# Masked cross-attention, causal self-attention and expert feed-forward in one kernel

A Trainium2 kernel in raw Bass, and a series of changes to it. Each change is traced through the code, then its result is given.

Each engine runs its own instruction stream, and named semaphores order the streams. Queries and context are split into high and low fp16 parts. In the opening the tensor engine alternates query pieces with "max units", each writing 1024 score columns to `MB` or `OB`; the vector engine reduces them to one maximum per head, and the scalar engine issues a small DMA that puts the resulting shift into row 0 of that head's slot in `qh`. The main loop runs 64 pairs of context tiles: `qk` fills the two score areas `SC`, the scalar engine exponentiates them, the vector engine forms the low part, and `av` accumulates in `OB` for eight heads at a time while `head_unit` computes maxima nine heads ahead. `sums_ready` tells the tensor engine that `OB` may be started again and the sync engine that a group of `osum` is written, after which the output projection, self-attention and feed-forward follow.

## The inputs

The reference program's inputs, by name, type and shape:

~~~text
x: float32 [4, 128, 128]
ctx_1024: float32 [4, 2048, 128]
mask_BxS2_bf1: bool [4, 2048]
L0_xattn_ln1_s: float32 [128]
L0_xattn_ln1_b: float32 [128]
L0_xattn_lnc_s: float32 [128]
L0_xattn_lnc_b: float32 [128]
L0_xattn_Wq: float32 [128, 1024]
L0_xattn_Wkv: float32 [128, 2048]
L0_xattn_null_kv: float32 [2, 64]
L0_xattn_Wo: float32 [1024, 128]
L0_xattn_lno_s: float32 [128]
L0_xattn_lno_b: float32 [128]
L0_attn_Wq: float32 [128, 128]
L0_attn_bq: float32 [128]
L0_attn_Wk: float32 [128, 128]
L0_attn_bk: float32 [128]
L0_attn_Wv: float32 [128, 128]
L0_attn_bv: float32 [128]
L0_attn_Wo: float32 [128, 128]
L0_attn_norm_w: float32 [8]
L0_ffn_ln_g: float32 [128]
L0_ffn_ln_b: float32 [128]
L0_ffn_attn_w: float32 [128, 128]
L0_ffn_attn_b: float32 [128]
L0_ffn_gate_w: float32 [128, 8]
L0_ffn_w1: float32 [8, 128, 512]
L0_ffn_b1: float32 [8, 512]
L0_ffn_w2: float32 [8, 512, 128]
L0_ffn_b2: float32 [8, 128]
L0_ffn_next_w: float32 [128, 128]
L0_ffn_next_b: float32 [128]
~~~

## The kernel

This version passes the check below. Parts that the changes do not touch are left out, as marked.

~~~python
from contextlib import ExitStack
import numpy as np
import concourse.bass as bass
from concourse import mybir
ALU = mybir.AluOpType
ACT = mybir.ActivationFunctionType
AX_X = mybir.AxisListType.X
F32 = mybir.dt.float32
F16 = mybir.dt.float16
U8 = mybir.dt.uint8
P = 128
B = 4
NCTX = 2048
JT = NCTX // P
NT = B * JT
H, DH = 16, 64
HT = H * DH // P
GH = 8
NG = B * H // GH
GW = GH * P
NHEADS = B * H
PAIRS = NG * JT // 2
AHEAD = 9
LATE = NHEADS - AHEAD
SHIFT = 60000.0
QSCALE = H ** -0.5
H2, D2 = 16, 8
E, FF = 8, 512
FT = FF // P
TE = 32
WSCALE = 64.0
W = B * P
(V_LN1S, V_LN1B, V_LNCS, V_LNCB, V_G, V_B, V_AB, V_NK, V_NV, V_B1) = range(10)
V_B2 = V_B1 + E * FT
NVEC = V_B2 + E
R_BQKV, R_NEXTB, R_LNOS, R_LNOB, R_NW = 0, 3 * P, 4 * P, 5 * P, 6 * P
NROW = R_NW + D2
M_AW, M_NEXT, M_ATTN = 0, 4, 5
def build(nc, x, ctx_in, mask, Wq, Wkv, Wo, w1, w2, vectors, spread, squares, rope, out):
    with ExitStack() as ctx:
        def sb(name, shape, dt=F32):
            return ctx.enter_context(nc.sbuf_tensor(name, shape, dt))
        sems = {}
        def S(name):
            if name not in sems:
                sems[name] = ctx.enter_context(nc.semaphore(name))
            return sems[name]
# ... lines 48 to 127 left out
        ps = ctx.enter_context(nc.psum_tensor("ps", [P, 8, 512], F32))
        psf = ps[:, :, :].rearrange("p a n -> p (a n)")
        SC = [psf[:, 0:GW], psf[:, GW:2 * GW]]
        OB = psf[:, 2 * GW:3 * GW]
        MB = psf[:, 3 * GW:4 * GW]
# ... lines 133 to 163 left out
        hgl = arena[2][:, 1024:2048].bitcast(F16)
        hb = ql[:, :].bitcast(F32)[:, 0:2048]
        hg = ql[:, :].bitcast(F32)[:, 2048:4096]
        yT = arena[0][:, 0:512]
        fo = arena[0][:, 512:1024].rearrange("p (b n) -> p b n", b=B)
        fg = arena[0][:, 1024:1536].rearrange("p (b n) -> p b n", b=B)
        fin = arena[0][:, 1536:2048].rearrange("p (b n) -> p b n", b=B)
        ST_BANK = [4, 5, 5, 7]
        def by_parity(banks):
            return banks.rearrange("p (o j n) -> p o j n", o=2, n=P)
        def head_order(cols):
            return cols.rearrange("p (j o n) -> p o j n", o=2, n=P)
        UNITS = 2 * AHEAD
        QP = H // 2
        pieces = [("Q", k) for k in range(QP)] + [("W", 0), ("W", 1), ("C", 0)]
        opening = pieces[0:2]
        for unit in range(UNITS):
            opening.append(("u", unit))
            if unit % 2 and unit // 2 + 2 < len(pieces):
                opening.append(pieces[unit // 2 + 2])
        opening += pieces[UNITS // 2 + 2:]
        def of_pair(flat, k):
            return flat.rearrange("p (b h n) -> p h b n", b=B, h=H)[:, 2 * k:2 * k + 2]
        def heads_first(banks):
            return banks.rearrange("p (h b n) -> p h b n", h=2, b=B)
        block = ctx.enter_context(nc.Block())
        T, V, A, G = nc.tensor, nc.vector, nc.scalar, nc.gpsimd
        @block.sync
        def _(sp):
            sp.dma_start(vrow, vectors).then_inc(S("vec_in"), 16)
            sp.dma_start(mrow8[:, :], mask.rearrange("b (t p) -> (b t) p", p=P)).then_inc(S("mask_in"), 16)
            sp.dma_start(cx[:, 0:JT // 2, :],
                         ctx_in[0, 0:NCTX // 2].rearrange("(t p) d -> p t d", p=P)).then_inc(S("ctx_in0"), 16)
            sp.dma_start(cx[:, JT // 2:JT, :],
                         ctx_in[0, NCTX // 2:].rearrange("(t p) d -> p t d", p=P)).then_inc(S("ctx_in0"), 16)
            sp.dma_start(aw_in, squares[M_AW:M_NEXT].rearrange("k p n -> p k n")).then_inc(S("aw_in"), 16)
# ... lines 200 to 203 left out
            def rotate(b):
                for n, (dst, src) in enumerate(((cTh, ch), (cTl, cl))):
                    if b == 0:
                        sp.wait_ge(S("lo_split0" if n else "hi_split0"), 1)
                        if n == 0:
                            sp.wait_ge(S("hi_act"), 1)
                    if 2 * b + n:
                        sp.wait_ge(S("cT_ready"), 16 * (2 * b + n))
                    sp.dma_start_transpose(
                        dst[:, b * JT:(b + 1) * JT, :],
                        src[:, b * JT:(b + 1) * JT, :].rearrange("p t d -> p (t d)")).then_inc(S("cT_ready"), 16)
# ... lines 215 to 232 left out
            for g in range(NG - 1):
                sp.wait_ge(S("sums_ready"), g + 2)
                if g == 6:
                    sp.wait_ge(S("den_in"), 16 * 6 * GH)
                with sp.Fori(g * GH, (g + 1) * GH) as h:
                    sp.dma_start(den[:, bass.ds(h, 1)], osum[0:1, bass.ds(h * P, P)]).then_inc(S("den_in"), 16)
# ... lines 239 to 243 left out
        def _(gp):
            n = [0]
            def step(ins):
                n[0] += 1
                ins.then_inc(S("gp_step"), 1)
                gp.wait_ge(S("gp_step"), n[0])
            step(G.memset(ident[:, :], 0.0))
            step(G.affine_select(out=ident[:, :], in_=ident[:, :], compare_op=ALU.not_equal, fill=1.0,
                                 base=0, pattern=[[-1, P]], channel_multiplier=1))
            step(G.tensor_copy(dmat[:, :], ident[:, :]))
            G.memset(dmat[0:1, 1:P], -1.0).then_inc(S("consts"), 1)
            step(G.memset(causal[:, :], 1.0))
            G.affine_select(out=causal[:, :], in_=causal[:, :], compare_op=ALU.is_ge, fill=0.0,
                            base=0, pattern=[[1, P]], channel_multiplier=-1).then_inc(S("causal"), 1)
            G.memset(wvo[:, :, P:P + 1], 0.0).then_inc(S("wvo_zero"), 1)
            gp.wait_ge(S("wvo_zero"), 1)
            G.memset(wvo[0:1, :, P:P + 1], 1.0).then_inc(S("wvo_pick"), 1)
            step(G.memset(mhalf[:, :], -0.5))
            gp.wait_ge(S("mask_col"), 1)
            gp.wait_ge(S("hi_split0"), 1)
            gp.wait_ge(S("hi_act"), 1)
            x0 = cx[:, 0:JT, :]
            G.tensor_tensor(x0, x0, mv[:, :, 0:1].to_broadcast([P, JT, P]), ALU.subtract).then_inc(S("centred0"), 1)
            for k in range(QP):
                gp.wait_ge(S("q32_ready"), k + 1)
                gp.wait_ge(S("qh_ready"), k + 1)
                for j in range(2):
                    last = G.tensor_tensor(of_pair(ql[:, :], k)[:, j], heads_first(p32[:, k % 2, :])[:, j],
                                           of_pair(qh[:, :], k)[:, j], ALU.subtract)
                last.then_inc(S("ql_ready"), 1)
            gp.wait_ge(S("wo_in"), 16)
            step(G.tensor_tensor(wo_sum[:, :, :], wo[:, 0:4, :], wo[:, 4:8, :], ALU.add))
            step(G.tensor_tensor(wo_sum[:, 0:2, :], wo_sum[:, 0:2, :], wo_sum[:, 2:4, :], ALU.add))
            G.tensor_tensor(wo_sum[:, 0, :], wo_sum[:, 0, :], wo_sum[:, 1, :], ALU.add).then_inc(S("wo_summed"), 1)
            for b in range(1, B):
                def fold(t):
                    w = P // 4
                    while w >= 1:
                        step(G.tensor_tensor(t[:, :, 0:w], t[:, :, 0:w], t[:, :, w:2 * w], ALU.add))
                        w //= 2
                gp.wait_ge(S(f"ctx_in{b}"), 16)
                xt = cx[:, b * JT:(b + 1) * JT, :]
                cht = ch[:, b * JT:(b + 1) * JT, :]
                clt = cl[:, b * JT:(b + 1) * JT, :]
                mt_b = mcol[:, b * JT:(b + 1) * JT]
                step(G.tensor_tensor(gp_sum, xt[:, :, 0:DH], xt[:, :, DH:P], ALU.add))
                fold(gp_sum)
                negmu = gp_col[:, 0, :]
                step(G.tensor_scalar(negmu, gp_sum[:, :, 0], -1.0 / P, 0.0, op0=ALU.mult, op1=ALU.add))
                step(G.tensor_tensor(xt, xt, negmu.unsqueeze(2).to_broadcast([P, JT, P]), ALU.add))
                step(G.tensor_tensor(gp_sq, xt, xt, ALU.mult))
                step(G.tensor_tensor(gp_sum, gp_sq[:, :, 0:DH], gp_sq[:, :, DH:P], ALU.add))
# ... lines 296 to 302 left out
                step(G.memset(clt[:, :, 0:1], 0.0))
                G.tensor_copy(cht[:, :, 0:1], mt_b.unsqueeze(2)).then_inc(S("c_split"), 1)
            gp.wait_ge(S("c_split"), B - 1)
            gp.wait_ge(S("g_mm"), QP)
            gp.wait_ge(S("wvo_mm"), 2)
            gp.wait_ge(S("c0_mm"), 1)
            for k in range(4):
                gp.wait_ge(S("w_in"), 16 * (k + 1))
                half = slice(4 * (k % 2), 4 * (k % 2) + 4)
                hi, lo = ((w1h, w1l) if k < 2 else (w2h, w2l))
                hi, lo = (w[:, half].rearrange("p e t n -> p (e t n)") for w in (hi, lo))
                step(G.tensor_scalar(w_stage, w_stage, WSCALE, 0.0, op0=ALU.mult, op1=ALU.add))
                step(G.tensor_copy(hi, w_stage))
                G.tensor_tensor(lo, w_stage, hi, ALU.subtract).then_inc(S("w_split"), 1)
            gp.wait_ge(S("sums_ready"), 7)
            G.memset(vz, 0.0).then_inc(S("vz_clear"), 1)
            G.memset(lateh[:, 0, :].bitcast(F32), 0.0).then_inc(S("st_clear"), 1)
            G.tensor_copy(ident16, ident[:, :]).then_inc(S("ident16"), 1)
            def sum_heads(n, b, heads, first):
                gp.wait_ge(S("zs_read"), n)
                w = heads // 2
                while w > 1:
                    step(G.tensor_tensor(zs[b % 2][:, first:first + w], zs[b % 2][:, first:first + w],
                                         zs[b % 2][:, first + w:first + 2 * w], ALU.add))
                    w //= 2
                step(G.tensor_tensor(y3[:, b, :], zs[b % 2][:, first], zs[b % 2][:, first + 1], ALU.add))
                G.tensor_tensor(y3[:, b, :], y3[:, b, :], c0[:, :], ALU.add).then_inc(S("y_gp"), 1)
            def rsqrt(name, s_, dst, src, scale, e, w):
                gp.wait_ge(S(name + "_var"), s_ + 1)
                step(G.tensor_scalar(dst, src, scale, e, op0=ALU.mult, op1=ALU.add))
                G.tensor_tensor(dst, dst, mhalf[:, 0:w], ALU.pow).then_inc(S(name + "_rs"), 1)
            def norm_rs(name, s_, e):
                rsqrt(name, s_, rs2[:, 2 * s_:2 * s_ + 2], mv2[:, 2 * s_:2 * s_ + 2, 1], 1.0, e, 2)
            def cross_part(s_):
                gp.wait_ge(S("rope_ready"), 1)
                gp.wait_ge(S("qkv_ready"), s_ + 1)
                c3 = cross.rearrange("p (m d) -> p m d", d=D2)
                q3 = qk[:, s_ * 512:(s_ + 1) * 512].rearrange("p (m d) -> p m d", d=D2)
                for k in range(2):
                    G.tensor_tensor(c3[:, :, k::2], q3[:, :, 1 - k::2],
                                    sinw[:, k::2].unsqueeze(1).to_broadcast([P, DH, 4]), ALU.mult).then_inc(S("cross"), 1)
            def causal_cut(hb_):
                gp.wait_ge(S("squared"), hb_ + 1)
                pv = patt[:, hb_ % 4, :].rearrange("p (h q) -> p h q", h=GH)
                G.affine_select(out=pv, in_=pv, compare_op=ALU.is_ge, fill=0.0, base=0,
                                pattern=[[0, GH], [1, P]], channel_multiplier=-1).then_inc(S("cut_gp"), 1)
            sum_heads(4, 0, H, 0)
            sum_heads(8, 1, H, 0)
            norm_rs("y", 0, 1e-6)
            norm_rs("x1", 0, 1e-5)
            sum_heads(12, 2, H, 0)
            sum_heads(14, 3, GH, 0)
            cross_part(0)
            norm_rs("y", 1, 1e-6)
            causal_cut(0)
            norm_rs("x1", 1, 1e-5)
            causal_cut(1)
            causal_cut(2)
            cross_part(1)
            causal_cut(3)
            causal_cut(5)
            causal_cut(7)
        @block.scalar
        def _(act):
            act.dma_start(x_sb[:, :, :], x.rearrange("b t d -> t b d")).then_inc(S("x_in"), 16)
            act.dma_start(wq, Wq).then_inc(S("wq_in"), 16)
            act.dma_start(wkv, Wkv).then_inc(S("wkv_in"), 16)
            act.dma_start(wo, Wo.rearrange("(t p) n -> p t n", p=P)).then_inc(S("wo_in"), 16)
            def root(name, dst, src, e, scale=1.0):
                act.wait_ge(S(name + "_var"), 1)
                A.activation(dst, src, ACT.Sqrt, bias=eps[:, e:e + 1], scale=scale).then_inc(S(name + "_sd"), 1)
            root("x", sd2[:, :], mv2[:, :, 1], 3, 1.0 + 1e-6)
            act.wait_ge(S("wqT_mm"), 1)
            A.activation(wqT, OB.rearrange("p (t n) -> p t n", t=HT), ACT.Copy).then_inc(S("wqT_ready"), 1)
            act.wait_ge(S("xnT_mm"), 1)
            A.activation(xnT, ps[:, 6, :], ACT.Identity, bias=col[:, V_LN1B:V_LN1B + 1],
# ... lines 379 to 385 left out
            for t in range(JT // 2):
                last = A.activation(ch[:, t, 1:P], cx[:, t, 1:P], ACT.Identity, bias=nmr[:, t:t + 1], scale=rmask[:, t:t + 1])
            last.then_inc(S("hi_act"), 1)
            act.wait_ge(S("absorb_mm"), 1)
            even = by_parity(psf[:, 2 * GW:4 * GW])[:, 0]
            A.activation(absorb.rearrange("p (j o) d -> p o j d", o=2)[:, 0, :, 1:P], even[:, :, 1:P], ACT.Copy).then_inc(S("absorb_even"), 1)
            A.activation(nullm[:, :].rearrange("p (j o) -> p o j", o=2)[:, 0], even[:, :, 0], ACT.Copy).then_inc(S("absorb_even"), 1)
            def queries_hi(k):
                act.wait_ge(S("g_mm"), k + 1)
                A.activation(of_pair(qh[:, :], k), heads_first(SC[k % 2]), ACT.Identity,
                             bias=qbias[:, 0:1]).then_inc(S("qh_ready"), 1)
                if k >= 2:
                    act.wait_ge(S("ql_ready"), k - 1)
                A.activation(p32[:, k % 2, :], SC[k % 2], ACT.Identity, bias=qbias[:, 0:1]).then_inc(S("q32_ready"), 1)
            def row_to_slot(h):
                act.wait_ge(S("m_ready"), h + 1)
                if not (isinstance(h, int) and h == 0):
                    act.wait_ge(S("row_ready"), h * 16)
                act.dma_start(qh[0:1, bass.ds(h * P, P)], mall[:, bass.ds(h, 1)]).then_inc(S("row_ready"), 16)
            for what, k in opening:
                if what == "Q":
                    queries_hi(k)
                elif what == "W":
                    act.wait_ge(S("wvo_mm"), k + 1)
                    A.activation(wvo[:, k * GH:(k + 1) * GH, 0:P].rearrange("p (j o) n -> p o j n", o=2),
                                 by_parity(SC[k]), ACT.Copy).then_inc(S("wvo_ready"), 1)
                elif what == "C":
                    act.wait_ge(S("c0_mm"), 1)
                    A.activation(c0[:, :], ps[:, 0, 0:P], ACT.Copy).then_inc(S("c0_ready"), 1)
                    A.activation(awT[:, :], ps[:, 1, :], ACT.Copy).then_inc(S("c0_ready"), 1)
                elif k % 2 and k >= 3:
                    row_to_slot(k // 2 - 1)
            def exps(s2, pr, with_row=False):
                act.wait_ge(S("qk"), pr * 2 + (s2 + 1))
                if not (isinstance(pr, int) and pr == 0):
                    act.wait_ge(S("pl_ready"), pr * 2 + (s2 - 1))
                A.activation(p32[:, s2, :], SC[s2], ACT.Exp).then_inc(S("p32_ready"), 1)
                if with_row:
                    row_to_slot(pr + (AHEAD - 1))
                if not (isinstance(pr, int) and pr == 0):
                    act.wait_ge(S("av"), pr * 2 + (s2 - 1))
                A.activation(ph[:, s2, :], SC[s2], ACT.Exp).then_inc(S("ph_ready"), 1)
            exps(0, 0, True)
            exps(1, 0)
            with act.Fori(1, LATE) as pr:
                exps(0, pr, True)
                exps(1, pr)
            exps(0, LATE, True)
            act.wait_ge(S("null_arg"), 1)
            A.activation(pnull[:, :], pnull[:, :], ACT.Exp).then_inc(S("pnull"), 1)
            exps(1, LATE)
            def tokens_T(s_, bank):
                act.wait_ge(S("uT_mm"), s_ + 1)
                A.activation(uT[:, s_ * 2 * P:(s_ + 1) * 2 * P], ps[:, bank, 0:2 * P], ACT.Copy).then_inc(S("uT_ready"), 1)
            def squares_of(s_):
                act.wait_ge(S("qkv_ready"), s_ + 1)
                A.activation(qk_sq, qk[:, s_ * 512:(s_ + 1) * 512], ACT.Square).then_inc(S("qk_squared"), 1)
            def root_rms(s_):
                act.wait_ge(S("rms_var"), s_ + 1)
                v = rms[:, s_ * DH:(s_ + 1) * DH]
                A.activation(v, v, ACT.Sqrt, bias=eps[:, 2:3], scale=1.0 / D2).then_inc(S("rms_sd"), 1)
            def second_copies(s_):
                act.wait_ge(S("st_hi"), s_ + 1)
                b2 = slice(2 * s_, 2 * s_ + 2)
                A.activation(st[:, b2, 0, :, 2 * D2:3 * D2], st[:, b2, 0, :, 0:D2], ACT.Copy).then_inc(S("st_copy"), 1)
                A.activation(st[:, b2, 1, :, D2:2 * D2], st[:, b2, 1, :, 0:D2], ACT.Copy).then_inc(S("st_copy"), 1)
            def parts_T(b):
                act.wait_ge(S("stT_mm"), b + 1)
                A.activation(stT[:, b].rearrange("p s g n -> p (s g n)"), ps[:, ST_BANK[b], :].bitcast(F16),
                             ACT.Copy).then_inc(S(f"stT{b}"), 1)
            def values(s_):
                act.wait_ge(S("val_ready"), s_ + 1)
                act.wait_ge(S("vz_clear"), 1)
                vz5 = vz.rearrange("p (b g x) -> p b g x", b=B, g=4)
                v5 = val.rearrange("p (b g j d) -> p b g j d", b=B, g=4, d=D2)
                for k in range(4):
                    A.activation(vz5[:, 2 * s_:2 * s_ + 2, :, k * (32 + D2):k * (32 + D2) + D2],
                                 v5[:, 2 * s_:2 * s_ + 2, :, k, :], ACT.Copy).then_inc(S("vz_ready"), 1)
            def square_pattern(hb_):
                act.wait_ge(S("s2_mm"), hb_ + 1)
                if hb_ >= 4:
                    act.wait_ge(S("z_mm"), hb_ - 3)
                A.activation(patt[:, hb_ % 4, :], SC[hb_ % 2], ACT.Square, scale=wm[:, 2:3]).then_inc(S("squared"), 1)
# ... lines 469 to 474 left out
            act.wait_ge(S("av"), NG * JT)
            A.activation(osum[:, (NG - 1) * GW + GW // 2:NG * GW], OB[:, GW // 2:GW], ACT.Copy).then_inc(S("last_sums"), 1)
            root_rms(0)
            second_copies(0)
# ... lines 479 to 502 left out
        def _(dve):
            n = [0]
            def step(ins):
                n[0] += 1
                ins.then_inc(S("dve_step"), 1)
            def settle():
                dve.wait_ge(S("dve_step"), n[0])
            def done(ins, name, c=1):
                ins.then_inc(S(name), 1)
                dve.wait_ge(S(name), c)
            def moments(src, name, tiles=range(B)):
                for t in tiles:
                    step(V.bn_stats(stats2[:, t, :], src[:, t, :]))
                settle()
                for t in tiles:
                    step(V.bn_aggr(mv2[:, t, :], stats2[:, t, :]))
                settle()
                dve.sem_inc(S(name + "_var"), 1)
            def one_over(dst, src, name):
                dve.wait_ge(S(name + "_sd"), 1)
                step(V.reciprocal(dst[:, :], src[:, :]))
                settle()
            def normalise(dst, src, r, ready, tiles=range(B)):
                for t in tiles:
                    V.tensor_scalar(dst[:, t, :], src[:, t, :], mv2[:, t, 0:1], r[:, t:t + 1],
                                    op0=ALU.subtract, op1=ALU.mult).then_inc(S(ready), 1)
                dve.wait_ge(S(ready), tiles[-1] + 1)
            for i, e in enumerate((1e-5, 1e-6, float(np.finfo(np.float32).eps), 1e-11, 1e-10)):
# ... lines 531 to 542 left out
            step(V.tensor_copy(lmat[:, 0:1], V_col(col, V_LNCB)))
            V.tensor_scalar(lmat[:, 1:P], dmat[:, 1:P], V_col(col, V_LNCS), None, op0=ALU.mult).then_inc(S("lmat"), 1)
            dve.wait_ge(S("mask_mm"), 1)
            V.tensor_copy(mcol[:, :], ps[:, 7, 0:NT]).then_inc(S("mask_col"), 1)
# ... lines 547 to 572 left out
            settle()
            dve.sem_inc(S("hi_split0"), 1)
            dve.wait_ge(S("wvT_raw"), 1)
            V.tensor_scalar(wvT[:, :, 0:1], wvT[:, :, 0:1], V_col(col, V_NV), None,
                            op0=ALU.subtract).then_inc(S("wvT_ready"), 1)
            dve.wait_ge(S("wvT_mm"), 1)
            step(V.memset(absorb[:, :, 0:1], 0.0))
            dve.wait_ge(S("absorb_mm"), 2)
            odd = by_parity(psf[:, 2 * GW:4 * GW])[:, 1]
            step(V.tensor_copy(absorb.rearrange("p (j o) d -> p o j d", o=2)[:, 1, :, 1:P], odd[:, :, 1:P]))
            step(V.tensor_copy(nullm[:, :].rearrange("p (j o) -> p o j", o=2)[:, 1], odd[:, :, 0]))
            settle()
            dve.sem_inc(S("absorb_odd"), 1)
            dve.wait_ge(S("null_mm"), 1)
            done(V.tensor_scalar(nneg[:, :], SC[1][:, 0:NHEADS], -1.0, None, op0=ALU.mult), "nulls")
            dve.wait_ge(S("centred0"), 1)
            x0, cl0 = cx[:, 0:JT, :], cl[:, 0:JT, :]
            step(V.tensor_tensor(x0, x0, rmask[:, :].unsqueeze(2).to_broadcast([P, JT, P]), ALU.mult))
            settle()
            step(V.tensor_tensor(cl0, x0, ch[:, 0:JT, :], ALU.subtract))
            settle()
            V.memset(cl0[:, :, 0:1], 0.0).then_inc(S("lo_split0"), 1)
            def unit_max(h, half, src, m=0):
                dve.wait_ge(S("max_mm"), h * 2 + (half + 1))
                V.tensor_reduce(mx[:, m, half:half + 1], src, op=ALU.max, axis=AX_X, negate=True).then_inc(S("max_read"), 1)
            def head_max(h, m=0):
                dve.wait_ge(S("max_read"), h * 2 + 2)
                V.tensor_tensor(mt[:, :], mx[:, m, 0:1], mx[:, m, 1:2], ALU.min).then_inc(S("mt_ready"), 1)
                dve.wait_ge(S("mt_ready"), h + 1)
                V.scalar_tensor_tensor(out=mall[:, bass.ds(h, 1)], in0=mt[:, :], scalar=SHIFT,
                                       in1=nneg[:, bass.ds(h, 1)], op0=ALU.add, op1=ALU.min).then_inc(S("m_ready"), 1)
            for k in range(UNITS):
                unit_max(k // 2, k % 2, [MB, OB][k % 2], k // 2 % 2)
                if k % 2 == 0 and k:
                    head_max(k // 2 - 1, (k // 2 - 1) % 2)
            head_max(AHEAD - 1, (AHEAD - 1) % 2)
            dve.wait_ge(S("row_in"), 16)
            V.tensor_tensor(xb[:, :, :], x_sb[:, :, :], lnob.unsqueeze(1).to_broadcast([P, B, P]),
                            ALU.add).then_inc(S("xb_ready"), 1)
            dve.sem_inc(S("sums_ready"), 1)
            def lo_part(s2, pr):
                dve.wait_ge(S("ph_ready"), pr * 2 + (s2 + 1))
                V.tensor_tensor(pl[:, s2, :], p32[:, s2, :], ph[:, s2, :], ALU.subtract).then_inc(S("pl_ready"), 1)
            def scale_heads(n):
                dve.wait_ge(S("zh_mm"), n + 1)
                if n == 8:
                    dve.wait_ge(S("y_gp"), 1)
                if n == 12:
                    dve.wait_ge(S("y_gp"), 2)
                V.tensor_tensor(zs[n // 4 % 2][:, n % 4 * 4:n % 4 * 4 + 4], ps[:, 6 + n % 2, :].rearrange("p (h n) -> p h n", h=4),
                                rden[:, 4 * n:4 * n + 4].unsqueeze(2).to_broadcast([P, 4, P]), ALU.mult).then_inc(S("zs_read"), 1)
            def one_over_den(h0, h1, count):
                if count:
                    dve.wait_ge(S("den_in"), 16 * h1)
                step(V.tensor_tensor(den[:, h0:h1], den[:, h0:h1], pnull[:, h0:h1], ALU.add))
                settle()
                step(V.reciprocal(rden[:, h0:h1], den[:, h0:h1]))
                settle()
            def two(s_):
                return range(2 * s_, 2 * s_ + 2)
            def out_norm(s_):
                dve.wait_ge(S("y_gp"), 2 * s_ + 2)
                moments(y3, "y", two(s_))
                for t in two(s_):
                    step(V.scalar_tensor_tensor(out=yh[:, t, :], in0=y3[:, t, :], scalar=mv2[:, t, 0:1], in1=lnos,
                                                op0=ALU.subtract, op1=ALU.mult))
            def residual(s_):
                dve.wait_ge(S("y_rs"), s_ + 1)
                settle()
                for t in two(s_):
                    step(V.scalar_tensor_tensor(out=x1[:, t, :], in0=yh[:, t, :], scalar=rs2[:, t:t + 1], in1=xb[:, t, :],
                                                op0=ALU.mult, op1=ALU.add))
                settle()
                moments(x1, "x1", two(s_))
            def next_norm(s_):
                dve.wait_ge(S("x1_rs"), s_ + 1)
                normalise(u, x1, rs2, "u_ready", two(s_))
            def keep_sum(s_):
                b2 = slice(2 * s_, 2 * s_ + 2)
                step(V.tensor_tensor(x1u[:, b2], x1[:, b2], u[:, b2], ALU.add))
# ... lines 653 to 667 left out
            def rotated(s_):
                return qk_r[:, s_ * 512:(s_ + 1) * 512].rearrange("p (m d) -> p m d", d=D2)
            def rope_cos(s_):
                q = qk[:, s_ * 512:(s_ + 1) * 512]
                dve.wait_ge(S("qkv_mm"), s_ + 1)
                done(V.tensor_tensor(q.rearrange("p (b n) -> p b n", b=2), ps[:, 7, :].rearrange("p (b n) -> p b n", b=2),
                                     bqkv[:, 0:2 * P].unsqueeze(1).to_broadcast([P, 2, 2 * P]), ALU.add), "qkv_ready", s_ + 1)
                step(V.tensor_tensor(rotated(s_), q.rearrange("p (m d) -> p m d", d=D2),
                                     cosw[:, :].unsqueeze(1).to_broadcast([P, DH, D2]), ALU.mult))
            def rope_squares(s_):
                dve.wait_ge(S("val_mm"), s_ + 1)
                V.tensor_tensor(val[:, s_ * 2 * P:(s_ + 1) * 2 * P].rearrange("p (b n) -> p b n", b=2),
                                ps[:, [6, 4][s_], 2 * P:4 * P].rearrange("p (b n) -> p b n", b=2),
                                bqkv[:, 2 * P:3 * P].unsqueeze(1).to_broadcast([P, 2, P]), ALU.add).then_inc(S("val_ready"), 1)
                dve.wait_ge(S("qk_squared"), s_ + 1)
                V.tensor_reduce(rms[:, s_ * DH:(s_ + 1) * DH], qk_sq.rearrange("p (m d) -> p m d", d=D2), op=ALU.add,
                                axis=AX_X).then_inc(S("rms_var"), 1)
# ... lines 685 to 695 left out
            def rope_parts(s_):
                dve.wait_ge(S("st_clear"), 1)
                b2 = slice(2 * s_, 2 * s_ + 2)
                r5 = qk_r.rearrange("p (b s h d) -> p b s h d", b=B, s=2, h=H2)[:, b2]
                s5 = st[:, b2]
                done(V.tensor_copy(st.rearrange("p b s h c -> p (b s h) c")[:, s_ * DH:(s_ + 1) * DH, 0:D2], rotated(s_)), "st_hi", s_ + 1)
                V.tensor_tensor(s5[:, :, 0, :, D2:2 * D2], r5[:, :, 0], s5[:, :, 0, :, 0:D2], ALU.subtract).then_inc(S("st_lo"), 1)
                V.tensor_tensor(s5[:, :, 1, :, 2 * D2:3 * D2], r5[:, :, 1], s5[:, :, 1, :, 0:D2], ALU.subtract).then_inc(S("st_lo"), 1)
            def pair(pr, with_max=True, sums_of=None, scaled=None, mid=(), end=()):
                h = pr + AHEAD
                if with_max:
                    unit_max(h, 0, MB)
                lo_part(0, pr)
                for f, s_ in mid:
                    f(s_)
                if scaled is not None:
                    scale_heads(2 * scaled)
                if sums_of is not None:
                    dve.wait_ge(S("av"), sums_of * JT + JT)
                    V.tensor_copy(osum[:, bass.ds(sums_of * GW, GW)], OB).then_inc(S("sums_ready"), 1)
                if with_max:
                    unit_max(h, 1, MB)
                    head_max(h)
                if scaled is not None:
                    scale_heads(2 * scaled + 1)
                lo_part(1, pr)
                for f, s_ in end:
                    f(s_)
            pair(0)
            with dve.Fori(0, NG - 2) as g:
                with dve.Fori(1, 8) as p:
                    pair(g * 8 + p)
                pair(g * 8 + 8, sums_of=g)
            for pr in range(8 * (NG - 2) + 1, LATE):
                pair(pr)
            dve.wait_ge(S("m_ready"), NHEADS)
            done(V.tensor_tensor(pnull[:, :], mall[:, :], nneg[:, :], ALU.subtract), "null_arg")
            def first_den(_):
                dve.wait_ge(S("pnull"), 1)
                one_over_den(0, 48, 1)
            mids = {LATE: [(first_den, 0)], LATE + 5: [(out_norm, 0)], LATE + 6: [(next_norm, 0)], LATE + 8: [(rope_cos, 0)]}
            ends = {LATE + 5: [(residual, 0)], LATE + 6: [(keep_sum, 0)]}
            for pr in range(LATE, PAIRS):
                pair(pr, with_max=False, sums_of=NG - 2 if pr == 8 * (NG - 1) else None,
                     scaled=pr - LATE if pr < LATE + 7 else None, mid=mids.get(pr, ()), end=ends.get(pr, ()))
                if pr == LATE + 2:
# ... lines 742 to 745 left out
            dve.wait_ge(S("av"), NG * JT)
            V.tensor_copy(osum[:, (NG - 1) * GW:(NG - 1) * GW + GW // 2], OB[:, 0:GW // 2]).then_inc(S("sums_ready"), 1)
            rope_sum(0)
            dve.wait_ge(S("zh_mm"), 15)
# ... lines 750 to 781 left out
            for hb_ in (4, 6):
                dve.wait_ge(S("squared"), hb_ + 1)
                pv = patt[:, hb_ % 4, :].rearrange("p (h q) -> p h q", h=GH)
                V.tensor_tensor(pv, pv, causal[:, :].unsqueeze(1).to_broadcast([P, GH, P]), ALU.mult).then_inc(S("cut_dve"), 1)
            dve.wait_ge(S("z_mm"), 8)
            done(V.tensor_copy(zT, ps[:, 6, :]), "zT_ready")
# ... lines 788 to 799 left out
            done(V.tensor_copy(xah, xaT), "xah_ready")
            V.tensor_tensor(xal, xaT, xah, ALU.subtract).then_inc(S("xal_ready"), 1)
            def gelu_lo(c):
                dve.wait_ge(S("hg_ready"), 2 * c + 2)
                V.tensor_tensor(hgl[:, c * 512:(c + 1) * 512], hg[:, c * 512:(c + 1) * 512],
                                hgh[:, c * 512:(c + 1) * 512], ALU.subtract).then_inc(S("hgl_ready"), 1)
            for c in range(4):
                dve.wait_ge(S("h_mm"), c + 1)
# ... lines 808 to 828 left out
        def _(pe):
            def mm(o, a, b_, start=True, stop=True, **k):
                return T.matmul(o, a, b_, start=start, stop=stop, **k)
            pe.wait_ge(S("consts"), 1)
# ... lines 833 to 867 left out
            def queries(k):
                if k == 1:
                    pe.wait_ge(S("nulls"), 1)
                if k >= 2:
                    pe.wait_ge(S("q32_ready"), k - 1)
                for j in range(2):
                    last = mm(SC[k % 2][:, j * W:(j + 1) * W], absorb[:, 2 * k + j, :], xnT)
                last.then_inc(S("g_mm"), 1)
            def value_output(k):
                pe.wait_ge(S("q32_ready"), QP - 1 + k)
                if k == 0:
                    pe.wait_ge(S("wvT_ready"), 1)
                    pe.wait_ge(S("wo_in"), 16)
                for odd in range(2):
                    r = slice(odd * DH, (odd + 1) * DH)
                    for h in range(odd, GH, 2):
                        t = (k * GH + h) // 2
                        last = mm(by_parity(SC[k])[:, odd, h // 2, :], wvT[r, t, :], wo[r, t, :])
                last.then_inc(S("wvo_mm"), 1)
            def constants():
                pe.wait_ge(S("wvo_ready"), 1)
                pe.wait_ge(S("nvb"), 1)
                pe.wait_ge(S("wo_summed"), 1)
                mm(ps[:, 0, 0:P], nvb[:, :], wo_sum[:, 0, :])
                pe.wait_ge(S("aw_in"), 16)
                for k in range(4):
                    last = T.transpose(ps[:, 1, k * P:(k + 1) * P], aw_in[:, k, :], ident[:, :])
                last.then_inc(S("c0_mm"), 1)
            cTh_flat = cTh[:, :, :].rearrange("p t d -> p (t d)")
            def max_unit(h, half, dst):
                for c in range(2):
                    last = mm(dst[:, c * 512:(c + 1) * 512], qh[:, bass.ds(h * P, P)],
                              cTh_flat[:, bass.ds((h & 48) * P + (half * 1024 + c * 512), 512)])
                last.then_inc(S("max_mm"), 1)
            for what, k in opening:
# ... lines 903 to 908 left out
                else:
# ... lines 910 to 912 left out
                    if k >= 2:
                        pe.wait_ge(S("max_read"), k - 1)
                    max_unit(k // 2, k % 2, [MB, OB][k % 2])
            pe.wait_ge(S("cT_ready"), 32)
            pe.wait_ge(S("row_ready"), GH * 16)
            pe.wait_ge(S("ql_ready"), QP)
            pe.wait_ge(S("wvo_ready"), 2)
            pe.wait_ge(S("c0_ready"), 2)
            def qk(s2, pr):
                first = isinstance(pr, int) and pr == 0
                if not first:
                    pe.wait_ge(S("ph_ready"), pr * 2 + (s2 - 1))
                tile = (pr & 48) + (pr & 7) * 2 + s2
                q0 = (pr & 56) * P
                for kk, (wt, qs) in enumerate(((cTh, qh), (cTh, ql), (cTl, qh))):
                    for c in range(2):
                        last = mm(SC[s2][:, c * 512:(c + 1) * 512],
                                  wt[:, :, :].rearrange("p t d -> p (t d)")[:, bass.ds(tile * P, P)],
                                  qs[:, bass.ds(q0 + c * 512, 512)], start=kk == 0, stop=kk == 2)
                last.then_inc(S("qk"), 1)
            def av(s2, pr, start=False, stop=False):
                pe.wait_ge(S("pl_ready"), pr * 2 + (s2 + 1))
                if start:
                    pe.wait_ge(S("sums_ready"), (pr >> 3) + 1)
                tile = (pr & 48) + (pr & 7) * 2 + s2
                for kk, (wt, pp) in enumerate(((ch, ph), (ch, pl), (cl, ph))):
# ... lines 939 to 944 left out
            def head_unit(pr, half):
                h = pr + AHEAD
                pe.wait_ge(S("max_read"), h * 2 + half)
                if half == 0:
                    pe.wait_ge(S("cT_ready"), (h >> 4) * 32 + 16)
                max_unit(h, half, MB)
            def late_work(n):
                if n < 14:
                    if n >= 2:
                        pe.wait_ge(S("zs_read"), n - 1)
                    else:
                        pe.wait_ge(S("max_read"), 2 * NHEADS)
                    if n == 12:
                        pe.wait_ge(S("sums_ready"), NG)
                    for k in range(4 * n, 4 * n + 4):
                        last = mm(ps[:, 6 + n % 2, k % 4 * P:(k % 4 + 1) * P], osum[:, k * P:(k + 1) * P], wvo[:, k % H, 0:P])
                    last.then_inc(S("zh_mm"), 1)
                elif n == 14:
                    pe.wait_ge(S("zs_read"), 13)
                    tokens_T(0, 6)
                elif n == 15:
                    pe.wait_ge(S("zs_read"), 14)
                    project(0, 6)
            def tokens_T(s_, bank):
                for b in range(2):
                    pe.wait_ge(S("u_ready"), 2 * s_ + b + 1)
                    last = T.transpose(ps[:, bank, b * P:(b + 1) * P], u[:, 2 * s_ + b, :], ident[:, :])
                last.then_inc(S("uT_mm"), 1)
            def project(s_, bank):
                pe.wait_ge(S("uT_ready"), s_ + 1)
                for b in range(2):
                    last = mm(ps[:, 7, b * 2 * P:(b + 1) * 2 * P], uT[:, (2 * s_ + b) * P:(2 * s_ + b + 1) * P], awT[:, 0:2 * P])
                last.then_inc(S("qkv_mm"), 1)
                for b in range(2):
                    last = mm(ps[:, bank, (2 + b) * P:(3 + b) * P], uT[:, (2 * s_ + b) * P:(2 * s_ + b + 1) * P], awT[:, 2 * P:3 * P])
                last.then_inc(S("val_mm"), 1)
            def pair(pr, prev, with_max=True, start=False, stop=False, late=None):
                qk(0, pr)
                if prev is not None:
                    av(0, prev, start=start)
                if with_max:
                    head_unit(pr, 0)
                if late is not None:
                    late_work(2 * late)
                qk(1, pr)
                if prev is not None:
                    av(1, prev, stop=stop)
                if with_max:
                    head_unit(pr, 1)
                if late is not None:
                    late_work(2 * late + 1)
            pair(0, None)
            with pe.Fori(0, NG - 2) as g:
                p1 = g * 8 + 1
                pair(p1, p1 - 1, start=True)
                with pe.Fori(2, 8) as p:
                    pr = g * 8 + p
                    pair(pr, pr - 1)
                p8 = g * 8 + 8
                pe.wait_ge(S("row_ready"), p8 * 16 + 128)
                pe.wait_ge(S("cT_ready"), (p8 >> 4) * 32 + 32)
                pair(p8, p8 - 1, stop=True)
            for pr in range(8 * (NG - 2) + 1, PAIRS):
                if pr == 8 * (NG - 1):
                    pe.wait_ge(S("row_ready"), NHEADS * 16)
                pair(pr, pr - 1, with_max=pr < LATE, start=pr % 8 == 1, stop=pr % 8 == 0,
                     late=pr - LATE if pr >= LATE else None)
            av(0, PAIRS - 1)
            av(1, PAIRS - 1, stop=True)
            pe.wait_ge(S("sums_ready"), NG + 1)
            for k in range(GH):
                if k == GH // 2:
# ... lines 1017 to 1020 left out
            def parts_T(b):
                for s_ in range(2):
                    for q4 in range(4):
                        at = (s_ * 4 + q4) * P
                        last = T.transpose(ps[:, ST_BANK[b], :].bitcast(F16)[:, at:at + P],
                                           st[:, b, s_, 4 * q4:4 * q4 + 4, :].rearrange("p h c -> p (h c)"), ident16)
                last.then_inc(S("stT_mm"), 1)
# ... lines 1028 to 1121 left out
def V_col(col, i):
    return col[:, i:i + 1]
_X, _A, _F = "L0_xattn_", "L0_attn_", "L0_ffn_"
def _layout(inputs):
    def get(name):
        return np.ascontiguousarray(inputs[name])
# ... lines 1128 to 1138 left out
def _rope_constants():
    inv = (1.0 / np.float32(10000.0) ** (np.arange(0, D2, 2, dtype=np.float32) / np.float32(D2))).astype(np.float32)
    freqs = np.outer(np.arange(P, dtype=np.float32), inv).astype(np.float32)
    emb = np.concatenate([freqs, freqs], -1)
    sign = np.tile(np.array([-1.0, 1.0], np.float32), D2 // 2)
    return np.concatenate([np.cos(emb), np.sin(emb) * sign], -1).astype(np.float32)
def kernel(**inputs):
# ... lines 1146 to 1149 left out
    for name, a in _layout(inputs).items():
        arrays[f"in_{name}"] = a
        args.append(nc.dram_tensor(f"in_{name}", a.shape, mybir.dt.from_np(a.dtype), kind="ExternalInput").ap())
    args.append(nc.dram_tensor("out_0", (B, P, P), F32, kind="ExternalOutput").ap())
# ... lines 1154 to 1157 left out
~~~

## The check

Each version is built for the chip and then run in the instruction-level simulator with its race detector on. The run must end, and the outputs must be finite and agree with the reference within bounds. A version can fail by a data race (a PSUM bank conflict among them), a semaphore race, a deadlock, NaN or inf, wrong values, a read of memory that it has not written, or a refusal by the build. The simulator fills memory that was never written with NaN and refuses most reads of bytes that still belong to an earlier tile.

## Change 1, to the kernel above

~~~diff
--- before.py
+++ after.py
@@ -173,7 +173,7 @@
             return banks.rearrange("p (o j n) -> p o j n", o=2, n=P)
         def head_order(cols):
             return cols.rearrange("p (j o n) -> p o j n", o=2, n=P)
-        UNITS = 2 * AHEAD
+        UNITS = 2 * GH
         QP = H // 2
         pieces = [("Q", k) for k in range(QP)] + [("W", 0), ("W", 1), ("C", 0)]
         opening = pieces[0:2]
@@ -264,6 +264,8 @@
             gp.wait_ge(S("hi_act"), 1)
             x0 = cx[:, 0:JT, :]
             G.tensor_tensor(x0, x0, mv[:, :, 0:1].to_broadcast([P, JT, P]), ALU.subtract).then_inc(S("centred0"), 1)
+            gp.wait_ge(S("centred0"), 1)
+            G.tensor_tensor(x0, x0, rmask[:, :].unsqueeze(2).to_broadcast([P, JT, P]), ALU.mult).then_inc(S("centred0"), 1)
             for k in range(QP):
                 gp.wait_ge(S("q32_ready"), k + 1)
                 gp.wait_ge(S("qh_ready"), k + 1)
@@ -354,8 +356,8 @@
             sum_heads(14, 3, GH, 0)
             cross_part(0)
             norm_rs("y", 1, 1e-6)
+            norm_rs("x1", 1, 1e-5)
             causal_cut(0)
-            norm_rs("x1", 1, 1e-5)
             causal_cut(1)
             causal_cut(2)
             cross_part(1)
@@ -425,8 +427,9 @@
                 if not (isinstance(pr, int) and pr == 0):
                     act.wait_ge(S("av"), pr * 2 + (s2 - 1))
                 A.activation(ph[:, s2, :], SC[s2], ACT.Exp).then_inc(S("ph_ready"), 1)
-            exps(0, 0, True)
+            exps(0, 0)
             exps(1, 0)
+            row_to_slot(GH)
             with act.Fori(1, LATE) as pr:
                 exps(0, pr, True)
                 exps(1, pr)
@@ -585,13 +588,6 @@
             dve.sem_inc(S("absorb_odd"), 1)
             dve.wait_ge(S("null_mm"), 1)
             done(V.tensor_scalar(nneg[:, :], SC[1][:, 0:NHEADS], -1.0, None, op0=ALU.mult), "nulls")
-            dve.wait_ge(S("centred0"), 1)
-            x0, cl0 = cx[:, 0:JT, :], cl[:, 0:JT, :]
-            step(V.tensor_tensor(x0, x0, rmask[:, :].unsqueeze(2).to_broadcast([P, JT, P]), ALU.mult))
-            settle()
-            step(V.tensor_tensor(cl0, x0, ch[:, 0:JT, :], ALU.subtract))
-            settle()
-            V.memset(cl0[:, :, 0:1], 0.0).then_inc(S("lo_split0"), 1)
             def unit_max(h, half, src, m=0):
                 dve.wait_ge(S("max_mm"), h * 2 + (half + 1))
                 V.tensor_reduce(mx[:, m, half:half + 1], src, op=ALU.max, axis=AX_X, negate=True).then_inc(S("max_read"), 1)
@@ -603,13 +599,17 @@
                                        in1=nneg[:, bass.ds(h, 1)], op0=ALU.add, op1=ALU.min).then_inc(S("m_ready"), 1)
             for k in range(UNITS):
                 unit_max(k // 2, k % 2, [MB, OB][k % 2], k // 2 % 2)
+                if k == 1:
+                    dve.wait_ge(S("centred0"), 2)
+                    step(V.tensor_tensor(cl[:, 0:JT, :], cx[:, 0:JT, :], ch[:, 0:JT, :], ALU.subtract))
+                    settle()
+                    V.memset(cl[:, 0:JT, 0:1], 0.0).then_inc(S("lo_split0"), 1)
                 if k % 2 == 0 and k:
                     head_max(k // 2 - 1, (k // 2 - 1) % 2)
-            head_max(AHEAD - 1, (AHEAD - 1) % 2)
+            head_max(GH - 1, (GH - 1) % 2)
             dve.wait_ge(S("row_in"), 16)
             V.tensor_tensor(xb[:, :, :], x_sb[:, :, :], lnob.unsqueeze(1).to_broadcast([P, B, P]),
                             ALU.add).then_inc(S("xb_ready"), 1)
-            dve.sem_inc(S("sums_ready"), 1)
             def lo_part(s2, pr):
                 dve.wait_ge(S("ph_ready"), pr * 2 + (s2 + 1))
                 V.tensor_tensor(pl[:, s2, :], p32[:, s2, :], ph[:, s2, :], ALU.subtract).then_inc(S("pl_ready"), 1)
@@ -721,7 +721,15 @@
                 lo_part(1, pr)
                 for f, s_ in end:
                     f(s_)
-            pair(0)
+            for k in range(2 * GH, 2 * GH + 2):
+                unit_max(k // 2, k % 2, [MB, OB][k % 2])
+            head_max(GH)
+            lo_part(0, 0)
+            for k in range(2 * GH + 2, 2 * GH + 4):
+                unit_max(k // 2, k % 2, [MB, OB][k % 2])
+            dve.sem_inc(S("sums_ready"), 1)
+            head_max(AHEAD)
+            lo_part(1, 0)
             with dve.Fori(0, NG - 2) as g:
                 with dve.Fori(1, 8) as p:
                     pair(g * 8 + p)
@@ -993,7 +1001,11 @@
                     head_unit(pr, 1)
                 if late is not None:
                     late_work(2 * late + 1)
-            pair(0, None)
+            for s2 in range(2):
+                qk(s2, 0)
+                for k in range(2 * GH + 2 * s2, 2 * GH + 2 * s2 + 2):
+                    pe.wait_ge(S("max_read"), k - 1)
+                    max_unit(k // 2, k % 2, [MB, OB][k % 2])
             with pe.Fori(0, NG - 2) as g:
                 p1 = g * 8 + 1
                 pair(p1, p1 - 1, start=True)
~~~

The change shortens the opening to `2 * GH` units, moves the units of head 8 beside the first score tiles, with those of head 9, and gives the `rmask` multiply to the gpsimd engine. Two things are to be checked: whether the first `av` write to `OB` comes after the last `unit_max` read of it, and whether the `row_to_slot` calls issued can bring `row_ready` to every value waited for.

The last `unit_max` read of `OB` is unit 19, at `k` = 19. `dve.sem_inc(S("sums_ready"), 1)` follows it directly; `head_max(AHEAD)`, which holds the wait for `max_read` at 20, comes behind. In the printed lines the first `av` waits only for `pl_ready` at 1 and `sums_ready` at 1. The PSUM page of the Trainium skill states that a sequencer instruction waits for earlier work to be dispatched, not completed. The read of `OB` is therefore not ordered, but this fault lies behind `qk(0, 0)`.

`row_to_slot(k // 2 - 1)` runs at odd `k` from 3 to 15, so for heads 0 to 6: 7 × 16 = 112. The next calls name head 8, then `pr + (AHEAD - 1)` from 9 on; head 7 is skipped.

Before `qk(0, 0)` the tensor engine waits at `pe.wait_ge(S("row_ready"), GH * 16)`, for 128. The scalar engine waits in `exps(0, 0)` for `qk` at 1, ahead of `row_to_slot(GH)`, which itself asks for 128. The vector engine waits for `max_mm` at 17, from a unit behind that `qk`. The circle is closed.

Verdict: it deadlocks.

Result: the version deadlocked.

~~~text
DeadlockException: Deadlock detected!
simulate(): machine quiescent with 28 timeline(s) still parked — deadlock:
  core 0 I-1043: parked on SemWait { wait: SyncWait { sync_type: semaphore, id: 214, ant_name: Some("max_mm"), wait_mode: sem_ge_imm, wait_value: Some(17), wait_reg: None }, receive_overhead_ns: 7 }
  core 0 I-1045: parked on DeviceAcquire { device: Engine { engine: DVE, component: WAIT_STAGE }, role: OTHER, parts: DeviceParts { mask: 65535, mode: 0 } }
  core 0 I-1047: parked on DeviceAcquire { device: Engine { engine: DVE, component: WAIT_STAGE }, role: OTHER, parts: DeviceParts { mask: 65535, mode: 0 } }
  core 0 I-1049: parked on DeviceAcquire { device: Engine { engine: DVE, component: WAIT_STAGE }, role: OTHER, parts: DeviceParts { mask: 65535, mode: 0 } }
[cut]
~~~

## Change 2, to the kernel above

This one passes the check and is taken as given; later changes start from it.

~~~diff
--- before.py
+++ after.py
@@ -173,7 +173,7 @@
             return banks.rearrange("p (o j n) -> p o j n", o=2, n=P)
         def head_order(cols):
             return cols.rearrange("p (j o n) -> p o j n", o=2, n=P)
-        UNITS = 2 * AHEAD
+        UNITS = 2 * GH
         QP = H // 2
         pieces = [("Q", k) for k in range(QP)] + [("W", 0), ("W", 1), ("C", 0)]
         opening = pieces[0:2]
@@ -260,10 +260,16 @@
             G.memset(wvo[0:1, :, P:P + 1], 1.0).then_inc(S("wvo_pick"), 1)
             step(G.memset(mhalf[:, :], -0.5))
             gp.wait_ge(S("mask_col"), 1)
+            gp.wait_ge(S("wo_in"), 16)
+            step(G.tensor_tensor(wo_sum[:, :, :], wo[:, 0:4, :], wo[:, 4:8, :], ALU.add))
+            step(G.tensor_tensor(wo_sum[:, 0:2, :], wo_sum[:, 0:2, :], wo_sum[:, 2:4, :], ALU.add))
+            G.tensor_tensor(wo_sum[:, 0, :], wo_sum[:, 0, :], wo_sum[:, 1, :], ALU.add).then_inc(S("wo_summed"), 1)
             gp.wait_ge(S("hi_split0"), 1)
             gp.wait_ge(S("hi_act"), 1)
             x0 = cx[:, 0:JT, :]
             G.tensor_tensor(x0, x0, mv[:, :, 0:1].to_broadcast([P, JT, P]), ALU.subtract).then_inc(S("centred0"), 1)
+            gp.wait_ge(S("centred0"), 1)
+            G.tensor_tensor(x0, x0, rmask[:, :].unsqueeze(2).to_broadcast([P, JT, P]), ALU.mult).then_inc(S("centred0"), 1)
             for k in range(QP):
                 gp.wait_ge(S("q32_ready"), k + 1)
                 gp.wait_ge(S("qh_ready"), k + 1)
@@ -271,10 +277,6 @@
                     last = G.tensor_tensor(of_pair(ql[:, :], k)[:, j], heads_first(p32[:, k % 2, :])[:, j],
                                            of_pair(qh[:, :], k)[:, j], ALU.subtract)
                 last.then_inc(S("ql_ready"), 1)
-            gp.wait_ge(S("wo_in"), 16)
-            step(G.tensor_tensor(wo_sum[:, :, :], wo[:, 0:4, :], wo[:, 4:8, :], ALU.add))
-            step(G.tensor_tensor(wo_sum[:, 0:2, :], wo_sum[:, 0:2, :], wo_sum[:, 2:4, :], ALU.add))
-            G.tensor_tensor(wo_sum[:, 0, :], wo_sum[:, 0, :], wo_sum[:, 1, :], ALU.add).then_inc(S("wo_summed"), 1)
             for b in range(1, B):
                 def fold(t):
                     w = P // 4
@@ -354,8 +356,8 @@
             sum_heads(14, 3, GH, 0)
             cross_part(0)
             norm_rs("y", 1, 1e-6)
+            norm_rs("x1", 1, 1e-5)
             causal_cut(0)
-            norm_rs("x1", 1, 1e-5)
             causal_cut(1)
             causal_cut(2)
             cross_part(1)
@@ -415,6 +417,8 @@
                     A.activation(awT[:, :], ps[:, 1, :], ACT.Copy).then_inc(S("c0_ready"), 1)
                 elif k % 2 and k >= 3:
                     row_to_slot(k // 2 - 1)
+                    if k == UNITS - 1:
+                        row_to_slot(GH - 1)
             def exps(s2, pr, with_row=False):
                 act.wait_ge(S("qk"), pr * 2 + (s2 + 1))
                 if not (isinstance(pr, int) and pr == 0):
@@ -425,8 +429,9 @@
                 if not (isinstance(pr, int) and pr == 0):
                     act.wait_ge(S("av"), pr * 2 + (s2 - 1))
                 A.activation(ph[:, s2, :], SC[s2], ACT.Exp).then_inc(S("ph_ready"), 1)
-            exps(0, 0, True)
+            exps(0, 0)
             exps(1, 0)
+            row_to_slot(GH)
             with act.Fori(1, LATE) as pr:
                 exps(0, pr, True)
                 exps(1, pr)
@@ -585,13 +590,6 @@
             dve.sem_inc(S("absorb_odd"), 1)
             dve.wait_ge(S("null_mm"), 1)
             done(V.tensor_scalar(nneg[:, :], SC[1][:, 0:NHEADS], -1.0, None, op0=ALU.mult), "nulls")
-            dve.wait_ge(S("centred0"), 1)
-            x0, cl0 = cx[:, 0:JT, :], cl[:, 0:JT, :]
-            step(V.tensor_tensor(x0, x0, rmask[:, :].unsqueeze(2).to_broadcast([P, JT, P]), ALU.mult))
-            settle()
-            step(V.tensor_tensor(cl0, x0, ch[:, 0:JT, :], ALU.subtract))
-            settle()
-            V.memset(cl0[:, :, 0:1], 0.0).then_inc(S("lo_split0"), 1)
             def unit_max(h, half, src, m=0):
                 dve.wait_ge(S("max_mm"), h * 2 + (half + 1))
                 V.tensor_reduce(mx[:, m, half:half + 1], src, op=ALU.max, axis=AX_X, negate=True).then_inc(S("max_read"), 1)
@@ -603,13 +601,17 @@
                                        in1=nneg[:, bass.ds(h, 1)], op0=ALU.add, op1=ALU.min).then_inc(S("m_ready"), 1)
             for k in range(UNITS):
                 unit_max(k // 2, k % 2, [MB, OB][k % 2], k // 2 % 2)
+                if k == 1:
+                    dve.wait_ge(S("centred0"), 2)
+                    step(V.tensor_tensor(cl[:, 0:JT, :], cx[:, 0:JT, :], ch[:, 0:JT, :], ALU.subtract))
+                    settle()
+                    V.memset(cl[:, 0:JT, 0:1], 0.0).then_inc(S("lo_split0"), 1)
                 if k % 2 == 0 and k:
                     head_max(k // 2 - 1, (k // 2 - 1) % 2)
-            head_max(AHEAD - 1, (AHEAD - 1) % 2)
+            head_max(GH - 1, (GH - 1) % 2)
             dve.wait_ge(S("row_in"), 16)
             V.tensor_tensor(xb[:, :, :], x_sb[:, :, :], lnob.unsqueeze(1).to_broadcast([P, B, P]),
                             ALU.add).then_inc(S("xb_ready"), 1)
-            dve.sem_inc(S("sums_ready"), 1)
             def lo_part(s2, pr):
                 dve.wait_ge(S("ph_ready"), pr * 2 + (s2 + 1))
                 V.tensor_tensor(pl[:, s2, :], p32[:, s2, :], ph[:, s2, :], ALU.subtract).then_inc(S("pl_ready"), 1)
@@ -721,7 +723,15 @@
                 lo_part(1, pr)
                 for f, s_ in end:
                     f(s_)
-            pair(0)
+            for k in range(2 * GH, 2 * GH + 2):
+                unit_max(k // 2, k % 2, [MB, OB][k % 2])
+            head_max(GH)
+            lo_part(0, 0)
+            for k in range(2 * GH + 2, 2 * GH + 4):
+                unit_max(k // 2, k % 2, [MB, OB][k % 2])
+            head_max(AHEAD)
+            dve.sem_inc(S("sums_ready"), 1)
+            lo_part(1, 0)
             with dve.Fori(0, NG - 2) as g:
                 with dve.Fori(1, 8) as p:
                     pair(g * 8 + p)
@@ -993,7 +1003,11 @@
                     head_unit(pr, 1)
                 if late is not None:
                     late_work(2 * late + 1)
-            pair(0, None)
+            for s2 in range(2):
+                qk(s2, 0)
+                for k in range(2 * GH + 2 * s2, 2 * GH + 2 * s2 + 2):
+                    pe.wait_ge(S("max_read"), k - 1)
+                    max_unit(k // 2, k % 2, [MB, OB][k % 2])
             with pe.Fori(0, NG - 2) as g:
                 p1 = g * 8 + 1
                 pair(p1, p1 - 1, start=True)
~~~

## Change 3, on top of change 2

~~~diff
--- before.py
+++ after.py
@@ -173,7 +173,7 @@
             return banks.rearrange("p (o j n) -> p o j n", o=2, n=P)
         def head_order(cols):
             return cols.rearrange("p (j o n) -> p o j n", o=2, n=P)
-        UNITS = 2 * GH
+        UNITS = 2 * AHEAD
         QP = H // 2
         pieces = [("Q", k) for k in range(QP)] + [("W", 0), ("W", 1), ("C", 0)]
         opening = pieces[0:2]
~~~

The change sets `UNITS` back to `2 * AHEAD`, so the opening runs 18 units, and leaves the later loops over units `2 * GH` to `2 * GH + 3` as they are. Two things are to be checked: whether `max_mm` and `max_read` counts still name the units their waiters mean, and whether `m_ready` at `h + 1` means that column `h` of `mall` is written before `row_to_slot` reads it.

The opening now runs units 0 to 17 and raises `max_mm` and `max_read` to 18. The later loops still name units 16 to 19. For the repeated unit 16 the tensor engine asks `max_read` for 15 and the vector engine asks `max_mm` for 17; both are already met by opening units. The counts no longer name those units.

At `k` = 16 the loop calls `head_max(k // 2 - 1, (k // 2 - 1) % 2)` for head 7, making `m_ready` 8. After the loop `head_max(GH - 1, (GH - 1) % 2)` handles head 7 again and makes it 9 with column 8 of `mall` unwritten.

Both faults take effect behind the first instruction of that second call, which writes `mt`. Its wait, `max_read` at 16, is met by unit 15. The first call's `scalar_tensor_tensor` reads `mt` and was issued after unit 16, so the wait does not cover it: the write races with that read. Units 16 and 17 leave `mx[:, 1]` alone, so both writes carry one value and this overlap alone would not harm a chip; `m_ready` running ahead of the columns could.

Verdict: it fails with a data race.

Result: the version failed with a data race.

~~~text
RaceCondition: Single-core race (core 0)
WRITE(mt) without proper synchronization with prior op READ(mt) which is DVE instruction #112, but this WRITE is only synchronized with DVE instructions through #111.
Prior Instruction I-1047 : DVE TensorScalarPtr wait:S[mt_ready]>=8 out=[dt.float16@mall_set+7:[[64, 128], [1, 1]]] in=[dt.float32@mt_set:[[1, 128], [1, 1]], 60000, dt.float32@nneg_set+7:[[64, 128], [1, 1]]] op0=AluOpType.add reverse0=False op1=AluOpType.min reverse1=False apply_transpose=False is_tensor_scalar_addr=False is_scalar_tensor_tensor=True is_tensor_tensor_scan=False negate_second_output=False  update:S[m_ready]++1
[cut]
~~~

## Change 4, on top of change 2

~~~diff
--- before.py
+++ after.py
@@ -260,10 +260,6 @@
             G.memset(wvo[0:1, :, P:P + 1], 1.0).then_inc(S("wvo_pick"), 1)
             step(G.memset(mhalf[:, :], -0.5))
             gp.wait_ge(S("mask_col"), 1)
-            gp.wait_ge(S("wo_in"), 16)
-            step(G.tensor_tensor(wo_sum[:, :, :], wo[:, 0:4, :], wo[:, 4:8, :], ALU.add))
-            step(G.tensor_tensor(wo_sum[:, 0:2, :], wo_sum[:, 0:2, :], wo_sum[:, 2:4, :], ALU.add))
-            G.tensor_tensor(wo_sum[:, 0, :], wo_sum[:, 0, :], wo_sum[:, 1, :], ALU.add).then_inc(S("wo_summed"), 1)
             gp.wait_ge(S("hi_split0"), 1)
             gp.wait_ge(S("hi_act"), 1)
             x0 = cx[:, 0:JT, :]
@@ -277,6 +273,10 @@
                     last = G.tensor_tensor(of_pair(ql[:, :], k)[:, j], heads_first(p32[:, k % 2, :])[:, j],
                                            of_pair(qh[:, :], k)[:, j], ALU.subtract)
                 last.then_inc(S("ql_ready"), 1)
+            gp.wait_ge(S("wo_in"), 16)
+            step(G.tensor_tensor(wo_sum[:, :, :], wo[:, 0:4, :], wo[:, 4:8, :], ALU.add))
+            step(G.tensor_tensor(wo_sum[:, 0:2, :], wo_sum[:, 0:2, :], wo_sum[:, 2:4, :], ALU.add))
+            G.tensor_tensor(wo_sum[:, 0, :], wo_sum[:, 0, :], wo_sum[:, 1, :], ALU.add).then_inc(S("wo_summed"), 1)
             for b in range(1, B):
                 def fold(t):
                     w = P // 4
@@ -417,8 +417,6 @@
                     A.activation(awT[:, :], ps[:, 1, :], ACT.Copy).then_inc(S("c0_ready"), 1)
                 elif k % 2 and k >= 3:
                     row_to_slot(k // 2 - 1)
-                    if k == UNITS - 1:
-                        row_to_slot(GH - 1)
             def exps(s2, pr, with_row=False):
                 act.wait_ge(S("qk"), pr * 2 + (s2 + 1))
                 if not (isinstance(pr, int) and pr == 0):
~~~

The change moves the `wo_sum` additions back behind the `ql` loop on gpsimd and removes the `row_to_slot(GH - 1)` call at the last opening unit. Two things are to be checked: whether the remaining `row_to_slot` calls bring `row_ready` to `GH * 16` where the tensor and scalar engines wait for it, and whether `wo_summed` can be raised before `constants` needs it without a circular wait.

With `UNITS` at 16, `row_to_slot(k // 2 - 1)` runs at odd `k` from 3 to 15: heads 0 to 6, seven DMAs, `row_ready` at 112. The calls that remain are `row_to_slot(GH)` after `exps(1, 0)` and those inside `exps`, for heads 9 on. Head 7 has no call, although `head_max(GH - 1, (GH - 1) % 2)` raises its `m_ready`.

The `wo_sum` additions need `wo_in` and the end of the `ql` loop. That loop needs `q32_ready` and `qh_ready` at 8, from `queries_hi(7)`, which stands ahead of `("C", 0)` on the scalar engine. `constants` is the last opening piece, so `wo_summed` arrives without a circle.

After the opening the tensor engine stops at `pe.wait_ge(S("row_ready"), GH * 16)`: 128 against 112. The scalar engine stops in `exps(0, 0)`, waiting for `qk` at 1, which only `qk(0, 0)` behind that wait gives. `row_to_slot(GH)` lies behind `exps(1, 0)` and asks for 128 as well. The vector engine stops at `max_mm` 17, whose unit follows `qk(0, 0)`. The tensor and scalar engines wait on each other, and the kernel deadlocks.

Verdict: it deadlocks.

Result: the version deadlocked.

~~~text
DeadlockException: Deadlock detected!
simulate(): machine quiescent with 30 timeline(s) still parked — deadlock:
  core 0 I-1043: parked on SemWait { wait: SyncWait { sync_type: semaphore, id: 214, ant_name: Some("max_mm"), wait_mode: sem_ge_imm, wait_value: Some(17), wait_reg: None }, receive_overhead_ns: 7 }
  core 0 I-1045: parked on DeviceAcquire { device: Engine { engine: DVE, component: WAIT_STAGE }, role: OTHER, parts: DeviceParts { mask: 65535, mode: 0 } }
  core 0 I-1047: parked on DeviceAcquire { device: Engine { engine: DVE, component: WAIT_STAGE }, role: OTHER, parts: DeviceParts { mask: 65535, mode: 0 } }
  core 0 I-1049: parked on DeviceAcquire { device: Engine { engine: DVE, component: WAIT_STAGE }, role: OTHER, parts: DeviceParts { mask: 65535, mode: 0 } }
[cut]
~~~

## Change 5, on top of change 2

~~~diff
--- before.py
+++ after.py
@@ -429,9 +429,8 @@
                 if not (isinstance(pr, int) and pr == 0):
                     act.wait_ge(S("av"), pr * 2 + (s2 - 1))
                 A.activation(ph[:, s2, :], SC[s2], ACT.Exp).then_inc(S("ph_ready"), 1)
-            exps(0, 0)
+            exps(0, 0, True)
             exps(1, 0)
-            row_to_slot(GH)
             with act.Fori(1, LATE) as pr:
                 exps(0, pr, True)
                 exps(1, pr)
@@ -590,6 +589,13 @@
             dve.sem_inc(S("absorb_odd"), 1)
             dve.wait_ge(S("null_mm"), 1)
             done(V.tensor_scalar(nneg[:, :], SC[1][:, 0:NHEADS], -1.0, None, op0=ALU.mult), "nulls")
+            dve.wait_ge(S("centred0"), 1)
+            x0, cl0 = cx[:, 0:JT, :], cl[:, 0:JT, :]
+            step(V.tensor_tensor(x0, x0, rmask[:, :].unsqueeze(2).to_broadcast([P, JT, P]), ALU.mult))
+            settle()
+            step(V.tensor_tensor(cl0, x0, ch[:, 0:JT, :], ALU.subtract))
+            settle()
+            V.memset(cl0[:, :, 0:1], 0.0).then_inc(S("lo_split0"), 1)
             def unit_max(h, half, src, m=0):
                 dve.wait_ge(S("max_mm"), h * 2 + (half + 1))
                 V.tensor_reduce(mx[:, m, half:half + 1], src, op=ALU.max, axis=AX_X, negate=True).then_inc(S("max_read"), 1)
~~~

The change issues row 8 inside `exps(0, 0, True)` and adds a vector-engine block before the unit loop that scales `cx` by `rmask` and forms `cl`. Two things are to be checked: whether `row_to_slot(GH)` gets its `m_ready` count without waiting on work behind that call, and whether the first batch of `cx` is scaled once, with gpsimd and vector accesses ordered by `centred0`.

Inside `exps(0, 0, True)` the row call stands between the two exponentials and asks for `m_ready` at 9 and `row_ready` at 128. Rows 0 to 7 give 8 × 16 = 128. `m_ready` 9 comes from `head_max(GH)`, after units 16 and 17; the tensor engine issues these straight after `qk(0, 0)`, and the vector engine reduces them before `lo_part(0, 0)` asks for `ph_ready`. That call waits on nothing behind itself.

The gpsimd subtraction raises `centred0` to 1. Its own `rmask` multiply waits at `gp.wait_ge(S("centred0"), 1)`, and the new vector multiply waits at `dve.wait_ge(S("centred0"), 1)`. One increment releases both, and both read and write `cx[:, 0:JT, :]`. The vector multiply raises `dve_step`, which the gpsimd multiply does not wait for, so its read of `cx` races with the vector write. In either order `cx` is scaled twice, while `ch` is scaled once.

A second fault follows: the new block raises `lo_split0`, releasing the transpose of `cl`, while the branch at `k == 1` writes `cl` again. It stands behind the multiply in vector order.

Verdict: it fails with a data race.

Result: the version failed with a data race.

~~~text
RaceCondition: Single-core race (core 0)
READ(cx) without proper synchronization with prior op WRITE(cx) which is DVE instruction #78, but this READ is only synchronized with DVE instructions through #72.
Prior Instruction I-976 : DVE TensorTensor wait:S[centred0]>=1 out=[dt.float32@cx_set:[[8192, 128], [1, 2048]]] in=[dt.float32@cx_set:[[8192, 128], [1, 2048]], dt.float32@rmask_set:[[16, 128], [1, 16], [0, 128]]] op=AluOpType.mult  update:S[dve_step]++1
Current Instruction I-261 :  PL TensorTensor wait:S[centred0]>=1 out=[dt.float32@cx_set:[[8192, 128], [1, 2048]]] in=[dt.float32@cx_set:[[8192, 128], [1, 2048]], dt.float32@rmask_set:[[16, 128], [1, 16], [0, 128]]] op=AluOpType.mult  update:S[centred0]++1
~~~

## Change 6, on top of change 2

~~~diff
--- before.py
+++ after.py
@@ -176,12 +176,12 @@
         UNITS = 2 * GH
         QP = H // 2
         pieces = [("Q", k) for k in range(QP)] + [("W", 0), ("W", 1), ("C", 0)]
-        opening = pieces[0:2]
+        opening = pieces[0:1]
         for unit in range(UNITS):
             opening.append(("u", unit))
-            if unit % 2 and unit // 2 + 2 < len(pieces):
-                opening.append(pieces[unit // 2 + 2])
-        opening += pieces[UNITS // 2 + 2:]
+            if unit % 2:
+                opening.append(pieces[unit // 2 + 1])
+        opening += pieces[UNITS // 2 + 1:]
         def of_pair(flat, k):
             return flat.rearrange("p (b h n) -> p h b n", b=B, h=H)[:, 2 * k:2 * k + 2]
         def heads_first(banks):
@@ -401,7 +401,9 @@
                 A.activation(p32[:, k % 2, :], SC[k % 2], ACT.Identity, bias=qbias[:, 0:1]).then_inc(S("q32_ready"), 1)
             def row_to_slot(h):
                 act.wait_ge(S("m_ready"), h + 1)
-                if not (isinstance(h, int) and h == 0):
+                if isinstance(h, int) and h < GH:
+                    act.wait_ge(S("ql_ready"), h // 2 + 1)
+                else:
                     act.wait_ge(S("row_ready"), h * 16)
                 act.dma_start(qh[0:1, bass.ds(h * P, P)], mall[:, bass.ds(h, 1)]).then_inc(S("row_ready"), 16)
             for what, k in opening:
@@ -429,9 +431,8 @@
                 if not (isinstance(pr, int) and pr == 0):
                     act.wait_ge(S("av"), pr * 2 + (s2 - 1))
                 A.activation(ph[:, s2, :], SC[s2], ACT.Exp).then_inc(S("ph_ready"), 1)
-            exps(0, 0)
+            exps(0, 0, True)
             exps(1, 0)
-            row_to_slot(GH)
             with act.Fori(1, LATE) as pr:
                 exps(0, pr, True)
                 exps(1, pr)
~~~

The change starts the opening with one query piece instead of two, makes `row_to_slot` wait on `ql_ready` for heads below `GH`, and issues row 8 inside `exps(0, 0, True)`. Two things are to be checked: whether each row DMA into `qh` follows all earlier reads of that slot and `row_ready` still proves completion, and whether the new piece order leaves no circular wait among the engines.

Before its row DMA, row 0 of a `qh` slot is read by the max units of that head and by the `ql` subtraction of its pair. For `h` below 8, `m_ready` at `h + 1` follows both reductions of head `h`, and `ql_ready` at `h // 2 + 1` follows the subtraction of pair `h // 2`. Row 8 follows `qk` at 1, before which the tensor engine waited for `ql_ready` at 8. Rows 0 to 7 may now be in flight together, but row 8 itself waits for `row_ready` at 128. The Trainium skill's DMA page gives each DMA 16 increments in all, so 128 means that all eight have landed.

The list is now Q0, units 0 and 1, Q1, units 2 and 3, up to Q7, units 14 and 15, W0, W1, C. Row `h` is issued at unit `2 * h + 3`, after Q0 to Q(h+1), so its `ql_ready` needs only earlier pieces; row 7, at unit 15, needs only pair 3. Its `m_ready` needs only units up to `2 * h + 2`, or 15 for head 7. Row 8 needs units 16 and 17, issued after `qk(0, 0)` and reduced before `lo_part(0, 0)`. No circle forms.

Verdict: it passes the check.

Result: the version passed the check.
